# A change to a kernel

A Trainium2 kernel in raw Bass. Each change is traced through the code before it is run; then its result is given, and at the end why.

## The inputs

From the reference program:

~~~python
kernel_name = 'mk_adj_ffn_d1_adj_r2_9f2adb'
~~~

The reference program's inputs, by name, type and shape:

~~~text
x: float32 [2048, 512]
adj: float32 [2048, 2048]
L0_gnn_W_seq: float32 [512, 512]
L0_gnn_a1: float32 [32]
L0_gnn_a2: float32 [32]
L0_gnn_W_out: float32 [512, 512]
L0_gnn_b_out: float32 [512]
L0_ffn_proj: float32 [512, 16]
L0_ffn_C1: float32 [16, 256]
L0_ffn_Win1: float32 [513, 256]
L0_ffn_Wout1: float32 [2048, 256]
L0_ffn_C2: float32 [16, 256]
L0_ffn_Win2: float32 [2049, 256]
L0_ffn_Wout2: float32 [512, 256]
~~~

## The kernel

This version passes the check below. Parts that the changes do not touch are left out, as marked.

~~~python
from contextlib import ExitStack
import concourse.bass as bass
from concourse import mybir
F32 = mybir.dt.float32
F32R = mybir.dt.float32r
BF16 = mybir.dt.bfloat16
F8 = mybir.dt.float8e4
I8 = mybir.dt.int8
I32 = mybir.dt.int32
ALU = mybir.AluOpType
ACT = mybir.ActivationFunctionType
AX = mybir.AxisListType
P = 128
def gat_ffn(nc, x, adj_t, w_seq, a1, a2, w_out, b_out, proj, c1, win1, wout1_t, c2, win2, wout2_t, out):
    N, D = x.shape
    DH = a1.shape[0]
    H = D // DH
    T = N // P
    KD = D // P
    E, R = c1.shape
    KR = R // P
    O = win2.shape[0] - 1
    KO = O // P
    C = 4
    CT = N // C
    EPS = 1e-5
# ... lines 27 to 42 left out
    def up_to(tiles, j):
        return sum(k <= j for k in tiles)
    s1_dram = nc.dram_tensor("s1_rows", [H, N], F32, kind="Internal").ap()
    with ExitStack() as ctx:
# ... lines 47 to 52 left out
        def place(name, shape, dt=F32, over=None):
            size = size_of[dt]
            for n in shape[1:]:
                size *= n
            size = -(-size // 32) * 32
            offset = at[0] if over is None else over
            if over is None:
                at[0] += size
            assert offset + size <= SBUF_END, (name, offset + size - SBUF_END)
            return nc.alloc_sbuf_tensor_at(name, shape, dt, offset=offset)
        ident = place("ident", [P, P])
        ROWS_AT = at[0]
# ... lines 65 to 100 left out
        std = place("std", [P, T])
        rstd = place("rstd", [P, T])
        smax = place("smax", [P, H])
        shifted = place("shifted", [P, 3, T, H])
        HALF = KR * CT
        xn2_lo = place("xn2_lo", [P, KD, CT], F32R, ROWS_AT)
        z1_pre = place("z1_pre", [P, C, KR, CT], F32, ROWS_AT + 2 * 4 * HALF)
        z1_eighths = place("z1_parts", [P, 2 * C, HALF], F32R, ROWS_AT)
        def z1_parts(c):
            first = 0 if isinstance(c, int) and c == 0 else 9 - 3 * c
            return [z1_eighths[:, bass.ds(first + part, 1), :].rearrange("p a n -> p (a n)") for part in range(2)]
        at[0] = SEQ_AT
        STAGE_AT = at[0]
        PIECE = 2 * D
        stage = [place(f"stage{i}", [P, PIECE]) for i in range(2)]
        W_OUT_AT = at[0]
        w_out_hi = place("w_out_hi", [P, KD, D], F32R)
        w_out_lo = place("w_out_lo", [P, KD, D], F32R)
        b_hi = place("b_hi", [1, D], F32R)
        b_lo = place("b_lo", [1, D], F32R)
        ones = place("ones", [1, P], F32R)
        wout2_hi = place("wout2_hi", [P, KR, D], F32R, W_OUT_AT)
        wout2_lo = place("wout2_lo", [P, KR, D], F32R, W_OUT_AT + 4 * KR * D)
# ... lines 124 to 130 stand in the diff
        x2 = place("x2", [P, T, D])
        win1_hi = place("win1_hi", [P, KD, R], F32R)
        win1_lo = place("win1_lo", [P, KD, R], F32R)
        wout1_hi = place("wout1_hi", [P, KR, O], F32R)
        wout1_lo = place("wout1_lo", [P, KR, O], F32R)
        win2_hi = place("win2_hi", [P, KO, R], F32R)
        win2_lo = place("win2_lo", [P, KO, R], F32R)
        a_all = place("a_all", [P, T, 3 * E], F32R)
        u_sb = place("u_sb", [P, T, E])
        c_hl = place("c_hl", [3 * E, 2, R], F32R)
# ... lines 141 to 147 stand in the diff
        rstd2 = place("rstd2", [P, T])
        WORK_AT = at[0]
        hq = [place(f"hq{i}", [P, D]) for i in range(2)]
        h_hi = [place(f"h_hi{i}", [P, KD, P], F32R) for i in range(2)]
        h_lo = [place(f"h_lo{i}", [P, KD, P], F32R) for i in range(2)]
        y_exp = place("y_exp", [P, 2, D])
# ... lines 154 to 164 stand in the diff
        out_rows = place("out_rows", [P, 2, D], F32, STAGE_AT + 4 * KR * CT)
        at[0] = WORK_AT
        z_tmp = place("z_tmp", [P, KR, CT])
        z2_hi = place("z2_hi", [P, KR, CT], F32R)
        z2_lo = place("z2_lo", [P, KR, CT], F32R)
        h_full = [place(f"h_full{i}", [P, CT]) for i in range(2)]
        hr_hi = [place(f"hr_hi{i}", [P, CT], F32R) for i in range(HR)]
        hr_lo = [place(f"hr_lo{i}", [P, CT], F32R) for i in range(HR)]
        a_t = place("a_t", [3 * E, CT], F32R, W_OUT_AT + 8 * KD * D)
        w_out_v = w_out.rearrange("(k p) n -> p k n", p=P)
        wout1_v = wout1_t.rearrange("(k p) n -> p k n", p=P)
        win2_v = win2[0:O, :].rearrange("(k p) n -> p k n", p=P)
        def flat_kn(a):
            return a.rearrange("p k n -> p (k n)")
        pieces = []
        for k in range(0, KD, 2):
            pieces.append((w_out_v[:, k:k + 2, :], flat_kn(w_out_hi[:, k:k + 2, :]), flat_kn(w_out_lo[:, k:k + 2, :])))
        pieces.append((b_out.rearrange("(a n) -> a n", a=1), b_hi[:], b_lo[:]))
        W_OUT_PIECES = len(pieces)
        pieces.append((win1[0:D, :].rearrange("(k p) n -> p k n", p=P), flat_kn(win1_hi[:]), flat_kn(win1_lo[:])))
        WIN1_PIECES = len(pieces)
        for half in range(O // PIECE):
            for k in range(KR):
                o = slice(half * PIECE, (half + 1) * PIECE)
                pieces.append((wout1_v[:, k, o], wout1_hi[:, k, o], wout1_lo[:, k, o]))
        WOUT1_PIECES = len(pieces)
        for k in range(0, KO, PIECE // R):
            o = slice(k, k + PIECE // R)
            pieces.append((win2_v[:, o, :], flat_kn(win2_hi[:, o, :]), flat_kn(win2_lo[:, o, :])))
        WIN2_PIECES = len(pieces)
        pieces.append((wout2_t.rearrange("(k p) n -> p k n", p=P), flat_kn(wout2_hi[:]), flat_kn(wout2_lo[:])))
        def stage_of(n):
            hi = pieces[n][1]
            return stage[n % 2][0:hi.shape[0], 0:hi.shape[1]]
# ... lines 199 to 237 left out
        w_lo_ready = sem("w_lo_ready")
        small_in = sem("small_in")
        small_ready = sem("small_ready")
# ... lines 241 to 256 left out
        xn2_hi_ready = sem("xn2_hi_ready")
        xn2_lo_ready = sem("xn2_lo_ready")
        u_done = sem("u_done")
        u_ready = sem("u_ready")
# ... lines 261 to 264 left out
        var_ready = sem("var_ready")
        var_std_ready = sem("var_std_ready")
        delta_ready = sem("delta_ready")
        root_ready = sem("root_ready")
        a_ready = sem("a_ready")
# ... lines 270 to 294 left out
        def _(sp):
# ... lines 296 to 325 left out
            def load_piece(n):
                if n >= 2:
                    sp.wait_ge(w_lo_ready, n - 1)
                src, slot = pieces[n][0], stage_of(n)
                if len(src.shape) == 3:
                    slot = slot.rearrange("p (k n) -> p k n", k=src.shape[1])
# ... lines 332 to 335 left out
            sp.dma_start(proj_sb[:], proj.rearrange("(k p) n -> p k n", p=P)).then_inc(small_in, 16)
            for k in range(KR):
                sp.dma_start(bias1[:, k:k + 1], win1[D:D + 1, k * P:(k + 1) * P].rearrange("a p -> p a")).then_inc(small_in, 16)
                sp.dma_start(bias2[:, k:k + 1], win2[O:O + 1, k * P:(k + 1) * P].rearrange("a p -> p a")).then_inc(small_in, 16)
# ... lines 340 to 351 left out
            for s in range(3):
                sp.dma_start(c_raw[s * E:(s + 1) * E, 0, :], c1).then_inc(small_in, 16)
                sp.dma_start(c_raw[s * E:(s + 1) * E, 1, :], c2).then_inc(small_in, 16)
# ... lines 355 to 360 left out
                    sp.dma_start(x2[:, q * TQ:(q + 1) * TQ, :], x_view[:, q * TQ:(q + 1) * TQ, :]).then_inc(x2_in[q], 16)
            for n in range(W_OUT_PIECES + T // 2, len(pieces)):
                load_piece(n)
            with sp.Fori(0, T // 2) as tp:
                for i in range(2):
                    sp.wait_ge(o_ready, ONE + 2 * tp + i + 1)
                    sp.sem_inc(sp_passed_waits)
                    sp.dma_start(out_view[bass.ds(2 * tp + i, 1)].rearrange("a p n -> (a p) n"), out_rows[:, i, :])\
                        .then_inc(out_saved[i], 16)
            for i in range(2):
                sp.wait_ge(out_saved[i], 16 + 16 * T // 2)
        TPC = T // C
        SMALL_LOADS = 16 * (1 + 2 * KR + 6)
        FINAL_AT = {3: 0, 4: 1, 5: 2, 6: 3}
# ... lines 375 to 381 stand in the diff
            nc.gpsimd.memset(ident[:], 1.0).then_inc(ident_ready, 1)
            pool.wait_ge(ident_ready, 1)
            nc.gpsimd.affine_select(out=ident[:], in_=ident[:], compare_op=ALU.is_equal, fill=0.0, base=0,
                                    pattern=[[-1, P]], channel_multiplier=1).then_inc(ident_ready, 1)
            pool.wait_ge(smax_ready, 1)
            nc.gpsimd.partition_all_reduce(guard[:], smax[:], P, bass.bass_isa.ReduceOp.max).then_inc(guard_ready, 1)
            def cut_pos(h, j):
                if j not in POS_ON_POOL:
                    return
                if j % GROUP == min(k for k in POS_ON_POOL if k // GROUP == j // GROUP) % GROUP:
                    pool.wait_ge(bank_passed, BANKS * (NG * h + j // GROUP + 1))
                pool.wait_ge(neg_cut, SIGNS + T * h + j + 1)
                m = masks[j % RING]
                nc.gpsimd.tensor_tensor(m[:, 1, :].bitcast(I32), edges[:, j, :].bitcast(I32), m[:, 0, :].bitcast(I32),
                                        ALU.subtract).then_inc(pos_pool, 1)
            def combine(h):
                pool.wait_ge(scale_ready, h + 1)
                nc.gpsimd.tensor_tensor(scaled[:], sums[:, :, :, 0:DH], scale_n[:].unsqueeze(3).to_broadcast([P, T, 2, DH]),
                                        ALU.mult).then_inc(scaled_ready, 1)
                pool.wait_ge(scaled_ready, h + 1)
                nc.gpsimd.tensor_tensor(hidden[:, :, bass.ds(DH * h, DH)], scaled[:, :, 0, :], scaled[:, :, 1, :],
                                        ALU.add).then_inc(head_done, 1)
            def lo_piece(n):
                pool.wait_ge(w_hi_ready, n + 1)
                nc.gpsimd.tensor_tensor(pieces[n][2], stage_of(n), pieces[n][1].bitcast(F32), ALU.subtract)\
                    .then_inc(w_lo_ready, 1)
# ... lines 408 to 410 left out
                if is_last:
                    for n in range(W_OUT_PIECES):
                        lo_piece(n)
                else:
                    for j in range(GROUP):
                        cut_pos(h + 1, j)
                    combine(h)
            pool.wait_ge(edges_ready, T)
            for j in range(GROUP):
                cut_pos(0, j)
            with pool.Fori(0, H - 1) as h:
                head(h, False)
            head(H - 1, True)
            nc.gpsimd.iota(k_int[:], pattern=[[1, E]], base=1, channel_multiplier=0).then_inc(k_ready, 1)
# ... lines 425 to 431 stand in the diff
        @block.scalar
        def _(act):
            act.sem_inc(seq_ready, ONE)
            act.sem_inc(gate2_ready, ONE)
            act.sem_inc(h_full_ready, ONE)
            act.wait_ge(dve_step, T + 1 + T)
            nc.scalar.activation(std[:], mean_var[:, :, 1], ACT.Sqrt).then_inc(std_ready, 1)
            def copy_xn_t(t, i):
                act.wait_ge(xn_turned, t + 1)
                act.wait_ge(proj_done, t + 1)
                nc.scalar.activation(xn_t[i][:].rearrange("p k n -> p (k n)"), psum[i][:, :], ACT.Copy).then_inc(xn_t_ready, 1)
            def adj_tile(tp, i):
                act.wait_ge(adj_in[i], 16 * tp + 16)
                nc.scalar.activation(edges[:, bass.ds(2 * tp + i, 1), :].rearrange("p a n -> p (a n)"), adj_stage[:, i, :],
# ... lines 446 to 509 left out
            def project_quarter(q):
                with act.Fori(q * TPC // 2, (q + 1) * TPC // 2 - (q == C - 1)) as tp:
                    for i in range(2):
                        t = 2 * tp + i
                        copy_h_hi(t + 1, 1 - i)
                        exp_y(t, i)
                        if q > 0:
                            copy_xn2_hi(t - TPC, i, P * (t - q * TPC))
                if q == C - 1:
                    copy_h_hi(T - 1, 1)
                    for i in range(2):
                        exp_y(T - 2 + i, i)
                        copy_xn2_hi(T - 2 + i - TPC, i, P * (TPC - 2 + i))
            def deviation(q):
                act.wait_ge(var2_ready, q + 1)
                ts = slice(q * TPC, (q + 1) * TPC)
                nc.scalar.activation(std2[:, ts], mean_var2[:, ts, 1], ACT.Sqrt).then_inc(std2_ready, 1)
            def norm_quarter(q):
                for t in range(TPC):
                    copy_xn2_hi(q * TPC + t, t % 2, t * P)
# ... lines 530 to 549 stand in the diff
            for q in range(C):
                if q > 1:
# ... lines 552 to 563 stand in the diff
                n += 1
            def copy_a_t(c):
                act.wait_ge(a_turned, c + 1)
                nc.scalar.activation(a_t[:], psum[0][0:3 * E, :], ACT.Copy).then_inc(a_t_ready, 1)
            def chunk(c, first, is_last):
                for o in range(KO):
                    n = KO * c + o
                    act.wait_ge(h_done, n + 1)
                    act.wait_ge(h_split, n + 1)
                    nc.scalar.activation(h_full[o % 2][:], psum[1 + o % 3][:, :], ACT.Gelu).then_inc(h_full_ready, 1)
                    if o in GATE2_AT:
                        k = GATE2_AT[o]
                        act.wait_ge(gate2_done, KR * c + k + 1)
                        if k == 0:
                            act.wait_ge(z2_tmp_ready, ONE + KR * c)
# ... lines 579 to 586 stand in the diff
                chunk(c, False, False)
            chunk(C - 1, False, True)
        @block.vector
        def _(dve):
            dve.sem_inc(s12_ready, ONE)
            steps = [0]
            def step(instruction):
                steps[0] += 1
                instruction.then_inc(dve_step, 1)
                dve.wait_ge(dve_step, steps[0])
            for q in range(4):
                dve.wait_ge(x_in[q], 16)
                with dve.Fori(q * TQ, (q + 1) * TQ) as t:
                    nc.vector.bn_stats(stats[:, bass.ds(t, 1), :].rearrange("p a s -> p (a s)"),
                                       x_rows[:, bass.ds(t, 1), :].rearrange("p a s -> p (a s)")).then_inc(dve_step, 1)
# ... lines 602 to 606 left out
            step(nc.vector.tensor_scalar(mean_var[:, :, 1], mean_var[:, :, 1], EPS, None, ALU.add))
            dve.wait_ge(std_ready, 1)
            step(nc.vector.reciprocal(rstd[:], std[:]))
            dve.wait_ge(w_seq_in, 16)
            dve.wait_ge(a_in, 32)
            for s in range(2):
                step(nc.vector.tensor_tensor(
                    wa_prod[:, s].rearrange("p k (h d) -> p (k h) d", d=DH),
                    w_seq_sb[:].rearrange("p k (h d) -> p (k h) d", d=DH),
                    a12[:, s:s + 1, :].to_broadcast([P, KD * H, DH]), ALU.mult))
            for s in range(2):
                nc.vector.tensor_reduce(wa[:, :, s * H:(s + 1) * H], wa_prod[:, s].rearrange("p k (h d) -> p k h d", d=DH),
                                        AX.X, ALU.add).then_inc(wa_ready, 1)
            def norm(t, i):
                nc.vector.tensor_scalar(xn[i][:], x_rows[:, bass.ds(t, 1), :].rearrange("p a s -> p (a s)"),
                                        mean_var[:, bass.ds(t, 1), 0:1].rearrange("p a s -> p (a s)"),
                                        rstd[:, bass.ds(t, 1)], ALU.subtract, ALU.mult).then_inc(xn_ready, 1)
# ... lines 624 to 628 left out
            norm(0, 0)
            norm(1, 1)
            with dve.Fori(0, T // 2 - 1) as tp:
                for i in range(2):
                    dve.wait_ge(xn_turned, 2 * tp + i + 1)
                    norm(2 * tp + i + 2, i)
# ... lines 635 to 639 left out
            nc.vector.tensor_reduce(smax[:], s2_all.rearrange("p t h -> p h t"), AX.X, ALU.max).then_inc(smax_ready, 1)
            nc.vector.tensor_scalar(neg_s2[:], s2_all, -1.0, None, ALU.mult).then_inc(shifted_ready, 1)
            dve.wait_ge(guard_ready, 1)
            guard_bc = guard[:].unsqueeze(1).to_broadcast([P, T, H])
            nc.vector.tensor_tensor(shifted[:, 0], s2_all, guard_bc, ALU.subtract).then_inc(shifted_ready, 1)
            step(nc.vector.tensor_tensor(shifted[:, 1], s1_all, guard_bc, ALU.add))
# ... lines 646 to 649 left out
            def split_values(h, i, base):
# ... lines 651 to 655 left out
                nc.vector.tensor_tensor(
                    weighted[:, :, :, 0:DH], seq[:, :, bass.ds(DH * h, DH)].unsqueeze(2).to_broadcast([P, T, 2, DH]),
                    wt.unsqueeze(3).to_broadcast([P, T, 2, DH]), ALU.mult).then_inc(dve_step, 1)
# ... lines 659 to 662 left out
                nc.vector.tensor_tensor(r, w, v[:, :, 0, :], ALU.subtract).then_inc(dve_step, 1)
# ... lines 664 to 666 left out
                nc.vector.tensor_tensor(v[:, :, 2, :], r, v[:, :, 1, :], ALU.subtract).then_inc(vals_ready, 1)
            def cut(h, i, j):
# ... lines 669 to 671 left out
                if j in SIGN_ON_DVE:
                    dve.wait_ge(neg_cut, T * h + j + 1)
                    nc.vector.tensor_scalar(g, s1_bc[i][:], neg_s2[:, j, bass.ds(h, 1)], EDGE, ALU.is_lt, ALU.mult)\
# ... lines 675 to 684 left out
            def empty_banks(h, base):
                dve.wait_ge(head_done, ONE + h)
                for b in range(BANKS):
                    dve.wait_ge(bank_passed, BANKS * (2 + NG * h + NG - 1) + b + 1)
                    nc.vector.tensor_reduce(
                        sums[:, b * Q_PER_BANK:(b + 1) * Q_PER_BANK].rearrange("p q s d -> p (q s) d"),
                        psum[b][:, 0:2 * Q_PER_BANK * SIDE].rearrange("p (g a d) -> p g d a", a=PART, d=DV),
                        AX.X, ALU.add).then_inc(bank_free, 1)
                dve.wait_ge(bank_free, BANKS * (h + 2))
                rs = row_scale[:, :, bass.ds(h, 1), :].rearrange("p t a s -> p t (a s)")
                nc.vector.tensor_tensor(den2[:], sums[:, :, :, DH], rs, ALU.mult).then_inc(dve_step, 1)
                dve.wait_ge(dve_step, base + 1)
                nc.vector.tensor_reduce(den[:], den2[:], AX.X, ALU.add).then_inc(dve_step, 1)
                dve.wait_ge(dve_step, base + 2)
                nc.vector.reciprocal(rden[:], den[:]).then_inc(dve_step, 1)
                dve.wait_ge(dve_step, base + 3)
                nc.vector.tensor_tensor(scale_n[:], rs, rden[:].unsqueeze(2).to_broadcast([P, T, 2]), ALU.mult)\
# ... lines 702 to 734 left out
            nc.vector.tensor_tensor(scaled[:], sums[:, :, :, 0:DH], scale_n[:].unsqueeze(3).to_broadcast([P, T, 2, DH]),
                                    ALU.mult).then_inc(scaled_ready, 1)
            dve.wait_ge(scaled_ready, H)
            nc.vector.tensor_tensor(hidden[:, :, DH * (H - 1):DH * H], scaled[:, :, 0, :], scaled[:, :, 1, :], ALU.add)\
                .then_inc(head_done, 1)
            dve.wait_ge(head_done, ONE + H)
            nc.vector.memset(ones[:].bitcast(F32), 1.0).then_inc(small_ready, 1)
            def small_parts():
                dve.wait_ge(small_in, SMALL_LOADS)
                nc.vector.tensor_copy(c_hl[:], c_raw[:]).then_inc(small_ready, 1)
                dve.wait_ge(small_ready, 2)
                nc.vector.tensor_tensor(c_hl[2 * E:3 * E], c_raw[2 * E:3 * E], c_hl[2 * E:3 * E].bitcast(F32), ALU.subtract)\
                    .then_inc(small_ready, 1)
            def cut_h_lo(t, i):
                dve.wait_ge(h_hi_ready, t + 1)
                nc.vector.tensor_tensor(flat_kn(h_lo[i][:]), psum[i][:, :], flat_kn(h_hi[i][:]).bitcast(F32), ALU.subtract)\
                    .then_inc(h_lo_ready, 1)
            def add_x(t, i):
# ... lines 753 to 755 left out
                nc.vector.scalar_tensor_tensor(out=x_plus[:, i, :], in0=psum[2 + i][:, :], scalar=0.0, in1=row,
                                               op0=ALU.max, op1=ALU.add).then_inc(x_plus_ready, 1)
                dve.wait_ge(y_exp_ready, t + 1)
                dve.wait_ge(x_plus_ready, 2 + t + 1)
                nc.vector.scalar_tensor_tensor(out=row, in0=y_exp[:, i, :], scalar=-1.0, in1=x_plus[:, i, :],
                                               op0=ALU.add, op1=ALU.add).then_inc(x2_ready, 1)
                dve.wait_ge(x2_ready, 2 + t + 1)
                nc.vector.bn_stats(stats2[:, bass.ds(t, 1), :].rearrange("p a s -> p (a s)"), row).then_inc(stats2_ready, 1)
            def norm(n, i):
                dve.wait_ge(xn2_turned, n + 1)
                nc.vector.tensor_scalar(xn2[i][:], x2[:, bass.ds(n, 1), :].rearrange("p a s -> p (a s)"),
                                        mean_var2[:, bass.ds(n, 1), 0:1].rearrange("p a s -> p (a s)"),
                                        rstd2[:, bass.ds(n, 1)], ALU.subtract, ALU.mult).then_inc(xn2_ready, 1)
            def cut_xn2_lo(n, i, column):
                dve.wait_ge(xn2_hi_ready, n + 1)
                nc.vector.tensor_tensor(
                    xn2_lo[:, :, bass.ds(column, P)], psum[4 + i][:, :].rearrange("p (k n) -> p k n", k=KD),
                    xn2_hi[:, :, bass.ds(column, P)].bitcast(F32), ALU.subtract)\
                    .then_inc(xn2_lo_ready, 1)
            def project_quarter(q):
                dve.wait_ge(x2_in[q], 16)
# ... lines 777 to 785 stand in the diff
                if q == C - 1:
                    cut_h_lo(T - 1, 1)
                    for i in range(2):
                        norm(T - 2 + i - TPC, i)
                        add_x(T - 2 + i, i)
                        cut_xn2_lo(T - 2 + i - TPC, i, P * (TPC - 2 + i))
            def moments(q):
                dve.wait_ge(stats2_ready, (q + 1) * TPC)
                for t in range(q * TPC, (q + 1) * TPC):
                    nc.vector.bn_aggr(mean_var2[:, t, :], stats2[:, t, :]).then_inc(mean_var2_ready, 1)
                dve.wait_ge(mean_var2_ready, (q + 1) * TPC)
                ts = slice(q * TPC, (q + 1) * TPC)
                nc.vector.tensor_scalar(mean_var2[:, ts, 1], mean_var2[:, ts, 1], EPS, None, ALU.add).then_inc(var2_ready, 1)
# ... lines 799 to 868 stand in the diff
            dve.sem_inc(x_plus_ready, 2)
            dve.sem_inc(x2_ready, 2)
            cut_h_lo(0, 0)
# ... lines 872 to 890 stand in the diff
                                               scalar=bias1[:, k:k + 1], in1=psum[0][:, :],
                                               op0=ALU.add, op1=ALU.mult).then_inc(z1_tmp_ready, 1)
            def split_z1(c):
                hi, lo = z1_parts(c)
                dve.wait_ge(z1_tmp_ready, KR * (c + 1))
                nc.vector.tensor_copy(hi, z_tmp[:].rearrange("p k n -> p (k n)")).then_inc(z1_hi_ready, 1)
                dve.wait_ge(z1_hi_ready, c + 1)
                nc.vector.tensor_tensor(lo, z_tmp[:].rearrange("p k n -> p (k n)"), hi.bitcast(F32), ALU.subtract).then_inc(z1_ready, 1)
            def start_z2(c):
                dve.wait_ge(gate2_ready, ONE + KR * (c + 1))
                dve.wait_ge(h_used, HR + KO * (c + 1))
                for k in range(KR):
                    nc.vector.scalar_tensor_tensor(out=z_tmp[:, k, :], in0=psum[4 + k][:, :], scalar=bias2[:, k:k + 1],
                                                   in1=gate2[:, k, :], op0=ALU.add, op1=ALU.mult).then_inc(z2_tmp_ready, 1)
            def split_z2(c):
                dve.wait_ge(z2_tmp_ready, ONE + KR * (c + 1))
                dve.wait_ge(o_done, ONE + TPC * c)
                nc.vector.tensor_copy(z2_hi[:], z_tmp[:]).then_inc(z2_hi_ready, 1)
                dve.wait_ge(z2_hi_ready, c + 1)
                nc.vector.tensor_tensor(z2_lo[:], z_tmp[:], z2_hi[:].bitcast(F32), ALU.subtract).then_inc(z2_ready, 1)
            def rows_out(c, t):
                n = TPC * c + t
                dve.wait_ge(o_done, ONE + n + 1)
                dve.wait_ge(out_saved[t % 2], 16 + 16 * ((TPC // 2) * c + t // 2))
                nc.vector.tensor_tensor(out_rows[:, t % 2, :], psum[6 + t % 2][:, :],
                                        x2[:, bass.ds(n, 1), :].rearrange("p a s -> p (a s)"), ALU.add).then_inc(o_ready, 1)
            def split_h(c, o):
                n = KO * c + o
                dve.wait_ge(h_full_ready, ONE + n + 1)
                dve.wait_ge(h_used, n + 1)
                nc.vector.tensor_copy(hr_hi[o % HR][:], h_full[o % 2][:]).then_inc(h_hi_cut, 1)
                dve.wait_ge(h_hi_cut, n + 1)
                nc.vector.tensor_tensor(hr_lo[o % HR][:], h_full[o % 2][:], hr_hi[o % HR][:].bitcast(F32), ALU.subtract)\
                    .then_inc(h_split, 1)
            def chunk(c, first, is_last):
                if not first:
                    dve.wait_ge(z1_ready, c + 1)
                    start_z2(c - 1)
                for o in range(KO):
                    split_h(c, o)
                    if o == 0 and not first:
                        split_z2(c - 1)
# ... lines 933 to 939 stand in the diff
                            dve.wait_ge(z1_ready, c + 1)
                            if not first:
                                dve.wait_ge(z2_ready, c)
                        start_z1(c + 1, k)
                        if k == KR - 1:
                            split_z1(c + 1)
            dve.sem_inc(h_split, 2)
            dve.sem_inc(z2_tmp_ready, ONE)
            dve.sem_inc(o_ready, ONE)
            dve.wait_ge(z1_pre_ready, KR * C)
            for k in range(KR):
                start_z1(0, k)
            split_z1(0)
            chunk(0, True, False)
            with dve.Fori(1, C - 1) as c:
                chunk(c, False, False)
            chunk(C - 1, False, True)
            start_z2(C - 1)
            split_z2(C - 1)
            for t in range(TPC):
                rows_out(C - 1, t)
        @block.tensor
        def _(pe):
# ... lines 963 to 1039 left out
            def turn_xn2(n, i):
                pe.wait_ge(xn2_ready, n + 1)
                pe.wait_ge(xn2_lo_ready, n + 1)
# ... lines 1043 to 1045 left out
            def project_quarter(q):
                with pe.Fori(q * TPC // 2, (q + 1) * TPC // 2 - (q == C - 1)) as tp:
                    for i in range(2):
# ... lines 1049 to 1051 left out
                        if q > 0:
                            turn_xn2(t - TPC, i)
                if q == C - 1:
                    turn_h(T - 1, 1, 16 * (T // 2))
                    for i in range(2):
                        out_project(T - 2 + i, i)
                        turn_xn2(T - 2 + i - TPC, i)
            def z1_pre_part(q, r):
                left, right = (win1_hi, win1_lo), (xn2_hi, xn2_lo)
                if KR * q + r > 0:
                    pe.wait_ge(z1_pre_ready, KR * q + r)
                for k in range(KD):
                    for l, s in HI_LO:
                        rhs = (xn2_hi, xn2_lo)[s][:, k, :]
# ... lines 1066 to 1078 stand in the diff
                           start=(k == 0), stop=False)
# ... lines 1080 to 1085 stand in the diff
            pe.sem_inc(xn2_turned, 2)
            pe.sem_inc(xn2_lo_ready, 2)
            pe.wait_ge(bank_free, BANKS * (H + 1))
            turn_h(0, 0, 16)
            pe.wait_ge(w_lo_ready, W_OUT_PIECES)
# ... lines 1091 to 1103 stand in the diff
                for t in range(TPC):
                    m = nc.tensor.transpose(psum[0][0:3 * E, t * P:(t + 1) * P], a_col[:, t, :], ident[:])
                m.then_inc(a_turned, 1)
            def gate(which, r, done):
                mm(psum[0][:, :], c_hl[:, which, r * P:(r + 1) * P], a_t[:], start=True, stop=True).then_inc(done, 1)
            def gate1(c, r):
                if r == 0:
                    pe.wait_ge(a_t_ready, c + 1)
                else:
                    pe.wait_ge(z1_tmp_ready, KR * c + r)
                gate(0, r, gate1_done)
            def final(c, t):
                pe.wait_ge(z2_ready, c + 1)
                pe.wait_ge(o_ready, ONE + TPC * c + max(t - 1, 0))
# ... lines 1118 to 1123 left out
            def chunk(c, first, is_last):
                z1 = [part.rearrange("p (k n) -> p k n", k=KR) for part in z1_parts(c)]
                def up(o):
# ... lines 1127 to 1129 left out
                    if first and o % (PIECE // P) == 0:
                        pe.wait_ge(w_lo_ready, WIN1_PIECES + KR * (o // (PIECE // P) + 1))
# ... lines 1132 to 1138 left out
                def down(o):
# ... lines 1140 to 1142 left out
                    if first and o % (PIECE // R) == 0:
                        pe.wait_ge(w_lo_ready, WOUT1_PIECES + o // (PIECE // R) + 1)
# ... lines 1145 to 1152 left out
                for o in range(2, KO):
                    up(o)
                    down(o - 2)
                    if o in FINAL_AT and not first:
# ... lines 1157 to 1177 left out
            pe.wait_ge(w_lo_ready, len(pieces))
            with pe.Fori(1, C - 1) as c:
                chunk(c, False, False)
            chunk(C - 1, False, True)
            for t in range(TPC):
                final(C - 1, t)
# ... lines 1184 to 1186 left out
def kernel(**inputs):
# ... lines 1188 to 1193 left out
    for name in _INS:
# ... lines 1195 to 1197 left out
        args.append(nc.dram_tensor(f"in_{name}_dram", a.shape, _mybir.dt.from_np(a.dtype), kind="ExternalInput").ap())
    n, d = inputs['x'].shape
    args.append(nc.dram_tensor("out_0_dram", (n, d), _mybir.dt.float32, kind="ExternalOutput").ap())
# ... lines 1201 to 1203 left out
~~~

## The check

Each version is built for the chip and then run in the instruction-level simulator with its race detector on. The run must end, and the outputs must be finite and agree with the reference within bounds. A version can fail by a data race, a semaphore race, a deadlock, NaN or inf, wrong values, a read of memory that it has not written, or a refusal by the build. The simulator fills memory that was never written with NaN and refuses most reads of bytes that still belong to an earlier tile.

## Change 1, to the kernel above

~~~diff
--- before.py
+++ after.py
@@ -124,7 +124,7 @@
         proj_sb = place("proj_sb", [P, KD, E])
         bias1 = place("bias1", [P, KR])
         bias2 = place("bias2", [P, KR])
-        keep = place("keep", [P, T // 2, E])
+        keep = place("keep", [P, T, E])
         c_raw = place("c_raw", [3 * E, 2, R])
         assert at[0] <= EDGES_AT
         at[0] = EDGES_AT
@@ -141,7 +141,7 @@
         k_int = place("k_int", [P, E], I32)
         k_row = place("k_row", [P, E])
         inv_k = place("inv_k", [P, E])
-        col = {n: place(f"col_{n}", [P, T // 2]) for n in ("sum", "mean", "var", "std", "rstd", "max", "support", "tau")}
+        col_all = {n: place(f"col_{n}", [P, T]) for n in ("sum", "mean", "var", "std", "rstd", "max", "support", "tau")}
         stats2 = place("stats2", [P, T, 6])
         mean_var2 = place("mean_var2", [P, T, 2])
         std2 = place("std2", [P, T])
@@ -154,11 +154,16 @@
         x_plus = place("x_plus", [P, 2, D])
         xn2 = [place(f"xn2_{i}", [P, D]) for i in range(2)]
         xn2_hi = place("xn2_hi", [P, KD, CT], F32R)
-        TH = T // 2
-        ENT = 4 * TH * E
-        ent_names = ("z", "sq", "rest", "sorted", "sorted2", "cum", "cum2", "mean",
-                     "msq", "root", "tau", "pick", "a")
-        ent = {n: place(f"ent_{n}", [P, TH, E], F32, WORK_AT + 4 * KR * CT + ENT * i) for i, n in enumerate(ent_names)}
+        ENT_TILES = (range(0, T // C), range(T // C, T))
+        ENT_AT_BYTE = (ROWS_AT + 5 * 4 * HALF, WORK_AT + 4 * KR * CT)
+        ent, col = [], []
+        for part, tiles in enumerate(ENT_TILES):
+            e = {}
+            for i, n in enumerate(("z", "sq", "rest", "sorted", "cum", "mean", "msq", "root", "tau", "pick")):
+                e[n] = place(f"ent{part}_{n}", [P, len(tiles), E], F32, ENT_AT_BYTE[part] + 4 * E * len(tiles) * i)
+            e["sorted2"], e["cum2"], e["a"] = e["sq"], e["rest"], e["mean"]
+            ent.append(e)
+            col.append({n: col_all[n][:, tiles[0]:tiles[-1] + 1] for n in col_all})
         HR = 4
         a_col = place("a_col", [P, T // C, 3 * E], F32, W_OUT_AT + 8 * KD * D + 4 * CT)
         gate2 = place("gate2", [P, KR, CT], F32, STAGE_AT)
@@ -375,7 +380,8 @@
         GATE2_AT = {7: 0, 8: 1}
         TURN_A_AT = 9
         GATE1_AT = {11: 0, 13: 1}
-        ENT_AT = (1, 4, 7)
+        ENT_AT = (0, 2, 4, 6)
+        ENT_ROOT_AT = (1, 5)
         @block.gpsimd
         def _(pool):
             pool.sem_inc(head_done, ONE)
@@ -425,7 +431,7 @@
             for n in range(W_OUT_PIECES, len(pieces)):
                 lo_piece(n)
             for c in range(C):
-                pool.wait_ge(a_ready, (c * TPC) // TH + 1)
+                pool.wait_ge(a_ready, min(c, 1) + 1)
                 if c > 0:
                     pool.wait_ge(a_turned, c)
                 nc.gpsimd.tensor_copy(a_col[:], a_all[:, c * TPC:(c + 1) * TPC, :].bitcast(F32)).then_inc(a_col_ready, 1)
@@ -530,20 +536,18 @@
             def z1_pre_quarter(q):
                 for k in range(KR):
                     if k == 1:
-                        if q == C - 1:
-                            ent_root(0, 1)
-                        act.wait_ge(u_done, q + 1)
+                        act.wait_ge(u_done, 2 * (q + 1))
                         nc.scalar.activation(u_sb[:, q * TPC:(q + 1) * TPC, :].rearrange("p t e -> p (t e)"),
                                              psum[7][:, 0:TPC * E], ACT.Copy).then_inc(u_ready, 1)
                     act.wait_ge(z1_pre_done, KR * q + k + 1)
                     nc.scalar.activation(z1_pre[:, q, k, :], psum[6][:, :], ACT.Copy).then_inc(z1_pre_ready, 1)
-            def ent_root(half, which):
+            def ent_root(part, which):
                 if which == 0:
-                    act.wait_ge(var_ready, half + 1)
-                    nc.scalar.activation(col["std"][:], col["var"][:], ACT.Sqrt).then_inc(var_std_ready, 1)
+                    act.wait_ge(var_ready, part + 1)
+                    nc.scalar.activation(col[part]["std"], col[part]["var"], ACT.Sqrt).then_inc(var_std_ready, 1)
                 else:
-                    act.wait_ge(delta_ready, half + 1)
-                    nc.scalar.activation(ent["root"][:], ent["msq"][:], ACT.Sqrt).then_inc(root_ready, 1)
+                    act.wait_ge(delta_ready, part + 1)
+                    nc.scalar.activation(ent[part]["root"][:], ent[part]["msq"][:], ACT.Sqrt).then_inc(root_ready, 1)
             act.sem_inc(y_low_ready, 2)
             copy_h_hi(0, 0)
             n = W_OUT_PIECES
@@ -552,12 +556,14 @@
                     z1_pre_quarter(q - 2)
                 project_quarter(q)
                 deviation(q)
+                if q == 2:
+                    ent_root(0, 0)
+                    ent_root(0, 1)
                 for _ in range(2):
                     hi_piece(n)
                     n += 1
             z1_pre_quarter(C - 2)
             norm_quarter(C - 1)
-            ent_root(0, 0)
             z1_pre_quarter(C - 1)
             while n < len(pieces):
                 hi_piece(n)
@@ -579,8 +585,8 @@
                         nc.scalar.activation(gate2[:, k, :], psum[0][:, :], ACT.Copy).then_inc(gate2_ready, 1)
                     if o == TURN_A_AT and not is_last:
                         copy_a_t(c + 1)
-                    if first and o in (ENT_AT[0] + 1, ENT_AT[1] + 1):
-                        ent_root(1, (ENT_AT[0] + 1, ENT_AT[1] + 1).index(o))
+                    if first and o in ENT_ROOT_AT:
+                        ent_root(1, ENT_ROOT_AT.index(o))
             copy_a_t(0)
             chunk(0, True, False)
             with act.Fori(1, C - 1) as c:
@@ -777,9 +783,9 @@
                 with dve.Fori(q * TPC // 2, (q + 1) * TPC // 2 - (q == C - 1)) as tp:
                     for i in range(2):
                         t = 2 * tp + i
-                        cut_h_lo(t + 1, 1 - i)
                         if q > 0:
                             norm(t - TPC, i)
+                        cut_h_lo(t + 1, 1 - i)
                         add_x(t, i)
                         if q > 0:
                             cut_xn2_lo(t - TPC, i, P * (t - q * TPC))
@@ -799,70 +805,76 @@
                 dve.wait_ge(std2_ready, q + 1)
                 nc.vector.reciprocal(rstd2[:, ts], std2[:, ts]).then_inc(rstd2_ready, 1)
                 dve.wait_ge(rstd2_ready, q + 1)
-            e = {n: v[:] for n, v in ent.items()}
-            flat = {n: v[:].rearrange("p t e -> p (t e)") for n, v in ent.items()}
             ent_steps = [0]
             def step(instruction):
                 ent_steps[0] += 1
                 instruction.then_inc(ent_step, 1)
                 dve.wait_ge(ent_step, ent_steps[0])
             def over_e(a):
-                return a.unsqueeze(2).to_broadcast([P, TH, E])
-            def over_t(a):
-                return a.unsqueeze(1).to_broadcast([P, TH, E])
+                return a.unsqueeze(2).to_broadcast([P, a.shape[1], E])
+            def over_t(a, part):
+                return a.unsqueeze(1).to_broadcast([P, len(ENT_TILES[part]), E])
+            def views(part):
+                e = {n: v[:] for n, v in ent[part].items()}
+                return e, {n: v.rearrange("p t e -> p (t e)") for n, v in e.items()}, col[part]
             def ent_constants():
                 dve.wait_ge(k_ready, 1)
                 step(nc.vector.tensor_copy(k_row[:], k_int[:]))
                 step(nc.vector.memset(keep[:], 1.0))
                 step(nc.vector.reciprocal(inv_k[:], k_row[:]))
                 step(nc.vector.memset(keep[:, :, 0:1], 0.0))
-            def ent_norm(half):
-                dve.wait_ge(u_ready, TH // TPC * (half + 1))
-                u = u_sb[:, half * TH:(half + 1) * TH, :]
-                step(nc.vector.tensor_reduce(col["sum"][:], u, AX.X, ALU.add))
-                step(nc.vector.tensor_scalar(col["mean"][:], col["sum"][:], 1.0 / E, None, ALU.mult))
-                step(nc.vector.tensor_tensor(e["z"], u, over_e(col["mean"][:]), ALU.subtract))
+            def ent_norm(part):
+                e, _, col = views(part)
+                dve.wait_ge(u_ready, (1, C)[part])
+                u = u_sb[:, ENT_TILES[part][0]:ENT_TILES[part][-1] + 1, :]
+                step(nc.vector.tensor_reduce(col["sum"], u, AX.X, ALU.add))
+                step(nc.vector.tensor_scalar(col["mean"], col["sum"], 1.0 / E, None, ALU.mult))
+                step(nc.vector.tensor_tensor(e["z"], u, over_e(col["mean"]), ALU.subtract))
                 step(nc.vector.tensor_tensor(e["sq"], e["z"], e["z"], ALU.mult))
-                step(nc.vector.tensor_reduce(col["sum"][:], e["sq"], AX.X, ALU.add))
-                nc.vector.tensor_scalar(col["var"][:], col["sum"][:], 1.0 / E, EPS, ALU.mult, ALU.add).then_inc(var_ready, 1)
-            def ent_sort(half):
-                dve.wait_ge(var_std_ready, half + 1)
-                step(nc.vector.reciprocal(col["rstd"][:], col["std"][:]))
-                step(nc.vector.tensor_tensor(e["z"], e["z"], over_e(col["rstd"][:]), ALU.mult))
+                step(nc.vector.tensor_reduce(col["sum"], e["sq"], AX.X, ALU.add))
+                nc.vector.tensor_scalar(col["var"], col["sum"], 1.0 / E, EPS, ALU.mult, ALU.add).then_inc(var_ready, 1)
+            def ent_sort(part):
+                e, _, col = views(part)
+                dve.wait_ge(var_std_ready, part + 1)
+                step(nc.vector.reciprocal(col["rstd"], col["std"]))
+                step(nc.vector.tensor_tensor(e["z"], e["z"], over_e(col["rstd"]), ALU.mult))
                 step(nc.vector.tensor_scalar(e["z"], e["z"], 0.5, None, ALU.mult))
-                step(nc.vector.tensor_reduce(col["max"][:], e["z"], AX.X, ALU.max))
-                step(nc.vector.tensor_tensor(e["z"], e["z"], over_e(col["max"][:]), ALU.subtract))
-                for t in range(TH):
+                step(nc.vector.tensor_reduce(col["max"], e["z"], AX.X, ALU.max))
+                step(nc.vector.tensor_tensor(e["z"], e["z"], over_e(col["max"]), ALU.subtract))
+                for t in range(len(ENT_TILES[part])):
                     i = nc.vector.max(e["sorted"][:, t, 0:8], e["z"][:, t, :])
                 step(i)
-                for t in range(TH):
+                for t in range(len(ENT_TILES[part])):
                     i = nc.vector.match_replace(e["rest"][:, t, :], e["sorted"][:, t, 0:8], e["z"][:, t, :], -1e30)
                 step(i)
-                for t in range(TH):
+                for t in range(len(ENT_TILES[part])):
                     i = nc.vector.max(e["sorted"][:, t, 8:16], e["rest"][:, t, :])
                 step(i)
+            def ent_delta(part):
+                e, flat, col = views(part)
                 step(nc.vector.tensor_tensor(e["sorted2"], e["sorted"], e["sorted"], ALU.mult))
-                kf = keep[:].rearrange("p t e -> p (t e)")
+                kf = keep[:, 0:len(ENT_TILES[part])].rearrange("p t e -> p (t e)")
                 step(nc.vector.tensor_tensor_scan(flat["cum"], kf, flat["sorted"], 0.0, ALU.mult, ALU.add))
                 step(nc.vector.tensor_tensor_scan(flat["cum2"], kf, flat["sorted2"], 0.0, ALU.mult, ALU.add))
-                step(nc.vector.tensor_tensor(e["mean"], e["cum"], over_t(inv_k[:]), ALU.mult))
-                step(nc.vector.tensor_tensor(e["msq"], e["cum2"], over_t(inv_k[:]), ALU.mult))
+                step(nc.vector.tensor_tensor(e["mean"], e["cum"], over_t(inv_k[:], part), ALU.mult))
+                step(nc.vector.tensor_tensor(e["msq"], e["cum2"], over_t(inv_k[:], part), ALU.mult))
                 step(nc.vector.tensor_tensor(e["cum"], e["mean"], e["mean"], ALU.mult))
                 step(nc.vector.tensor_tensor(e["msq"], e["msq"], e["cum"], ALU.subtract))
-                step(nc.vector.tensor_tensor(e["msq"], over_t(inv_k[:]), e["msq"], ALU.subtract))
+                step(nc.vector.tensor_tensor(e["msq"], over_t(inv_k[:], part), e["msq"], ALU.subtract))
                 nc.vector.tensor_scalar(e["msq"], e["msq"], 0.0, None, ALU.max).then_inc(delta_ready, 1)
-            def ent_values(half):
-                dve.wait_ge(root_ready, half + 1)
+            def ent_values(part):
+                e, _, col = views(part)
+                dve.wait_ge(root_ready, part + 1)
                 step(nc.vector.tensor_tensor(e["tau"], e["mean"], e["root"], ALU.subtract))
                 step(nc.vector.tensor_tensor(e["sq"], e["tau"], e["sorted"], ALU.is_le))
-                step(nc.vector.tensor_reduce(col["support"][:], e["sq"], AX.X, ALU.add))
-                step(nc.vector.tensor_tensor(e["pick"], over_t(k_row[:]), over_e(col["support"][:]), ALU.is_equal))
+                step(nc.vector.tensor_reduce(col["support"], e["sq"], AX.X, ALU.add))
+                step(nc.vector.tensor_tensor(e["pick"], over_t(k_row[:], part), over_e(col["support"]), ALU.is_equal))
                 step(nc.vector.tensor_tensor(e["pick"], e["pick"], e["tau"], ALU.mult))
-                step(nc.vector.tensor_reduce(col["tau"][:], e["pick"], AX.X, ALU.add))
-                step(nc.vector.tensor_tensor(e["z"], e["z"], over_e(col["tau"][:]), ALU.subtract))
+                step(nc.vector.tensor_reduce(col["tau"], e["pick"], AX.X, ALU.add))
+                step(nc.vector.tensor_tensor(e["z"], e["z"], over_e(col["tau"]), ALU.subtract))
                 step(nc.vector.tensor_scalar(e["z"], e["z"], 0.0, None, ALU.max))
                 step(nc.vector.tensor_tensor(e["a"], e["z"], e["z"], ALU.mult))
-                a = a_all[:, half * TH:(half + 1) * TH, :]
+                a = a_all[:, ENT_TILES[part][0]:ENT_TILES[part][-1] + 1, :]
                 step(nc.vector.tensor_copy(a[:, :, 0:E], e["a"]))
                 step(nc.vector.tensor_copy(a[:, :, 2 * E:3 * E], e["a"]))
                 nc.vector.tensor_tensor(a[:, :, E:2 * E], e["a"], a[:, :, 0:E].bitcast(F32), ALU.subtract).then_inc(a_ready, 1)
@@ -872,19 +884,20 @@
             for q in range(C):
                 project_quarter(q)
                 moments(q)
-                if q == 0:
+                if q == 1:
                     small_parts()
                     ent_constants()
+                if q == 2:
+                    ent_norm(0)
+                    ent_sort(0)
+                    ent_delta(0)
+                    ent_values(0)
             last = (C - 1) * TPC
-            for i in range(2):
-                norm(last + i, i)
-            ent_norm(0)
-            for t in range(2, TPC + 2):
-                cut_xn2_lo(last + t - 2, t % 2, (t - 2) * P)
-                if t < TPC:
-                    norm(last + t, t % 2)
-            ent_sort(0)
-            ent_values(0)
+            norm(last, 0)
+            for t in range(TPC):
+                if t + 1 < TPC:
+                    norm(last + t + 1, (t + 1) % 2)
+                cut_xn2_lo(last + t, t % 2, t * P)
             def start_z1(c, k):
                 dve.wait_ge(gate1_done, KR * c + k + 1)
                 nc.vector.scalar_tensor_tensor(out=z_tmp[:, k, :], in0=z1_pre[:, bass.ds(c, 1), k, :].rearrange("p a n -> p (a n)"),
@@ -933,7 +946,7 @@
                     if o in FINAL_AT and not first:
                         rows_out(c - 1, FINAL_AT[o])
                     if first and o in ENT_AT:
-                        (ent_norm, ent_sort, ent_values)[ENT_AT.index(o)](1)
+                        (ent_norm, ent_sort, ent_delta, ent_values)[ENT_AT.index(o)](1)
                     if o in GATE1_AT and not is_last:
                         k = GATE1_AT[o]
                         if k == 0:
@@ -1066,13 +1079,9 @@
                         m = mm(psum[6][:, :], left[l][:, k, r * P:(r + 1) * P], rhs, start=(k == 0 and l == s),
                                stop=(k == KD - 1 and s == 1))
                 m.then_inc(z1_pre_done, 1)
-            def first_factor(q):
-                pe.wait_ge(xn2_lo_ready, 2 + (q + 1) * TPC)
-                pe.wait_ge(w_lo_ready, WIN1_PIECES)
-                z1_pre_part(q, 0)
-                if q > 0:
-                    pe.wait_ge(u_ready, q)
-                for t in range(TPC):
+            def scores(q, tiles):
+                for t in tiles:
+                    pe.wait_ge(xn2_lo_ready, 2 + q * TPC + t + 1)
                     column = slice(t * P, (t + 1) * P)
                     for k in range(KD):
                         mm(psum[7][:, t * E:(t + 1) * E], xn2_hi[:, k, column].bitcast(F32), proj_sb[:, k, :],
@@ -1080,6 +1089,16 @@
                         m = mm(psum[7][:, t * E:(t + 1) * E], xn2_lo[:, k, column].bitcast(F32), proj_sb[:, k, :],
                                start=False, stop=(k == KD - 1))
                 m.then_inc(u_done, 1)
+            def first_factor(q):
+                pe.wait_ge(w_lo_ready, WIN1_PIECES)
+                if q == 0:
+                    pe.wait_ge(small_in, SMALL_LOADS)
+                else:
+                    pe.wait_ge(u_ready, q)
+                scores(q, range(TPC - 1))
+                pe.wait_ge(xn2_lo_ready, 2 + (q + 1) * TPC)
+                z1_pre_part(q, 0)
+                scores(q, [TPC - 1])
                 z1_pre_part(q, 1)
             pe.sem_inc(h_lo_ready, 2)
             pe.sem_inc(y_done, 2)
@@ -1091,13 +1110,12 @@
             pe.wait_ge(small_ready, 1)
             for q in range(C):
                 project_quarter(q)
-                if q == 0:
-                    pe.wait_ge(small_ready, 3)
-                else:
+                if q > 0:
                     first_factor(q - 1)
             for t in range(TPC):
                 turn_xn2((C - 1) * TPC + t, t % 2)
             first_factor(C - 1)
+            pe.wait_ge(small_ready, 3)
             def turn_a(c):
                 pe.wait_ge(a_col_ready, c + 1)
                 pe.sem_inc(pe_passed_waits)
~~~

### Trace

1. Hunks in order.
- `keep` goes from `T // 2` to `T` tiles; `col` becomes `col_all`, `T` wide.
- `ent`: one 13-buffer set becomes two 10-buffer sets (tiles 0..T/C-1 and the rest), with `sorted2`/`cum2`/`a` aliased on `sq`/`rest`/`mean`. Part 0 moves to `ROWS_AT + 5*4*HALF`.
- `ENT_AT` gets four entries; `ENT_ROOT_AT` is new.
- Pool: `a_ready` threshold `min(c, 1) + 1`.
- ACT: `u_done` threshold doubled; part 0 roots move to q == 2; part 1 roots use `ENT_ROOT_AT`.
- DVE: `norm` goes ahead of `cut_h_lo`; functions take a part; `ent_delta` is split off; part 0 runs after `moments(2)`; the tail loop is reordered; `small_parts` and `ent_constants` move to q == 1.
- PE: `scores` is split off and called twice per quarter; it waits on `small_in`; the `small_ready` 3 wait moves later.

2. Sizes. `psum[i][:, :]` reshaped by KD gives D = 512, and `psum[6][:, :]` copied into CT columns gives CT = 512, so N = 2048, T = 16, TPC = 4, KD = 4. `GATE1_AT` and `GATE2_AT` give KR = 2, and `sorted[:, t, 8:16]` gives E = 16. `HALF` = 1024. O is taken as 2048 (KO = 16).

3. Does `keep` break `assert at[0] <= EDGES_AT`? From SEQ_AT: stage 8192, w_out 16384, b 4096, ones 512, proj_sb 256, biases 64, `keep` now 1024, `c_raw` 2048: 32576 bytes. A seq of [P, 16, 512] fp32 takes 32768, so it fits if EDGES_AT follows that; the line is left out. `col_all` adds 8 × 32 = 256 bytes, and the total against SBUF_END cannot be formed.

4. Part 0 overlay. Bytes are ROWS_AT + 20480 up to 20480 + 10·256 = 23040. `z1_pre` starts at +8192 with 4096 per quarter, so quarter 3 is 20480..24576: it overlaps. Can ACT write `z1_pre[:, 3]` before DVE finishes with part 0? ACT waits `z1_pre_done` ≥ 7, PE's `z1_pre_part(3, 0)` waits `xn2_lo_ready` ≥ 18, and the last of those increments comes from `cut_xn2_lo(15)`, after `ent_values(0)` on DVE's strict FIFO queue. Ordered. `xn2_lo` (0..8192) and quarters 0 to 2 lie below 20480. Earlier tenants of the row area stand in left-out lines.

5. Part 1 overlay: WORK_AT + 4096 for 10·12·64 = 7680 bytes, ending at 11776. `z2_hi` and `z2_lo` occupy 4096..12288, so `h_full` is not reached. `h_hi`/`h_lo` of the projection share those bytes; DVE passes `wait_ge(z1_pre_ready, KR * C)` before chunk 0, and PE's last projections precede that. `split_z2(0)` comes in chunk 1, after `ent_values(1)` on DVE.

6. Aliases. `sq` is last read by the sum in `ent_norm`; `sorted2` is written in `ent_delta`, read by the second scan, and `sq` is rewritten in `ent_values`. `rest` is last read by the second `max`, which is stepped; then `cum2` writes it. `mean` is last read for `tau`; `a` is written afterwards. No value is lost.

7. Does the earlier `a_ready` let Pool clobber a live buffer? `a_col` sits at `W_OUT_AT + 8*KD*D + 4*CT`, exactly over `b_lo`, and `project_quarter(3)` still uses the bias. `a_ready` = 1 now fires before that quarter. Pool's copy, however, follows `lo_piece(n)` for every piece, each waiting `w_hi_ready` ≥ n + 1. Pieces: 3 + 1 + 4 + 4 + 1 = 13. ACT makes 3..10 in the four quarters; 11 and 12 come from `while n < len(pieces)`, after `z1_pre_quarter(C - 1)` waited for `z1_pre_done` = 8, hence after PE's last output projection. This suspicion is closed by `lo_piece` standing ahead of the copy.

8. Semaphore counts. `m.then_inc(u_done, 1)` stands outside the loop, so each quarter gives 2: ACT waits 2, 4, 6, 8. Every `then_inc` comes from PE in program order. The next quarter's bank 7 write waits `u_ready` ≥ q. For q = 0: scores on tiles 0..2, `z1_pre_part(0, 0)`, tile 3, `z1_pre_part(0, 1)`. ACT copies k = 0, waits `u_done` 2, then `z1_pre_done` 2. There is no circular wait. Within bank 7, tile t's start clears `has_written` for the bank, as the Trainium skill's PSUM page states, but earlier tiles' sums are complete and data stays.

9. `scores` reads `xn2_hi`, `xn2_lo` and `proj_sb`. The lo wait is 2 + 4q + t + 1, exactly past tile t given the preset of 2; `cut_xn2_lo` itself waits for hi. `proj_sb` is covered by `small_in` ≥ 16·11 = 176, the full total of all loads. `c_hl` is first used in `gate`, after the moved `small_ready` 3 wait.

10. Next quarter overwriting `xn2_lo`: the cut of tile 4 waits `xn2_hi_ready`, reached after `turn_xn2(4)`, which PE issues after `first_factor(0)`; the TensorE page states matmuls complete in program order. ACT's own wait in `copy_xn2_hi` is left out.

11. q == 2 handshake. DVE: `moments(2)` waits `std2_ready` 3 from `deviation(2)`; ACT then waits `var_ready` 1. DVE `ent_norm(0)` needs `u_ready` 1, produced by ACT's `z1_pre_quarter(0)` at the start of q = 2, whose PE work follows `project_quarter(1)`. `first_factor(0)` needs `w_lo_ready` 4; piece 3 is made at q = 0. ACT root 0, DVE sort and delta, ACT root 1, DVE values: each side waits on something already issued.

12. `norm` before `cut_h_lo`: `norm(n)` waits `xn2_turned` ≥ n + 1 with preset 2, so turn n - 2, from an earlier PE trip. Tail: norm 12, norm 13, cut 12, norm 14 (needs turn 12), cut 13, norm 15 (needs turn 13, which needs cut 11), cut 14, cut 15. PE turn 14 needs cut 12, already issued. It drains.

13. Chunk 0: DVE norm at o = 0, ACT root after gelu 1, sort at o = 2, delta at 4, ACT root after gelu 5, values at 6. Gelu 5 needs `h_split` 6, less preset 2, so split 3: done before delta. `split_h(6)` needs gelu 6, after root 2, which needs delta at o = 4. No cycle. Pool's c = 1 copy waits `a_ready` 2, after part 1 filled tiles 4..15; c = 0 needs tiles 0..3, all in part 0.

14. Operands: the new `col` entries are APs over contiguous column slices; `keep[:, 0:len]` flattens cleanly; `over_e` takes the width from its argument; local `col` in each function comes from `views`, which reads the outer list. DVE operands here are SBUF only, starting at partition 0.

15. Weighed: no printed line yields a fault. The riskiest new access is the early `a_ready` against `b_lo` under `a_col`, closed by `lo_piece` waits on `w_hi_ready`; next is part 0 over `z1_pre[:, 3]`, closed by `xn2_lo_ready` 18. What remains is the unformed space total and left-out tenants of the row area. The forecast is that the version passes.

Verdict before the run: it passes the check (chance of passing: 82 in 100).

### Result

The version passed the check.

## Why change 1 passed

A near version failed with a data race:

~~~text
RaceCondition: Single-core race (core 0)
READ(xn2_hi_147) without proper synchronization with prior op WRITE(xn2_hi_147) which is Activation instruction #312, but this READ is only synchronized with Activation instructions through #308.
Prior Instruction I-1071 : ACT Activation out=[dt.float32r@xn2_hi_147_set:R[Activation_tmp_1069][[2048, 128], [512, 4], [1, 128]]] in=[dt.float32@bank5_set:[[512, 128], [1, 512]], 0, 1, 0] func=ActivationFunctionType.Copy  update:S[xn2_hi_ready]++1
[cut]
~~~

From that version to this one:

~~~diff
--- before.py
+++ after.py
@@ -1097,4 +1097,5 @@
                     pe.wait_ge(u_ready, q)
                 scores(q, range(TPC - 1))
+                pe.wait_ge(xn2_lo_ready, 2 + (q + 1) * TPC)
                 z1_pre_part(q, 0)
                 scores(q, [TPC - 1])
~~~

The easiest place to break was the split of `first_factor`. Before the change it began with `pe.wait_ge(xn2_lo_ready, 2 + (q + 1) * TPC)`, which covered everything after it. Now `scores(q, range(TPC - 1))` runs first and waits tile by tile. For q = 0 its last wait is 2 + 0 + 2 + 1 = 5, which covers only tiles 0 to 2.

`z1_pre_part(q, 0)` then takes `rhs = (xn2_hi, xn2_lo)[s][:, k, :]`, all four tiles. The wait kept directly before it asks for 6, so `cut_xn2_lo` of tile 3 is done. That cut itself runs only after `dve.wait_ge(xn2_hi_ready, n + 1)`, so one semaphore covers both `xn2_hi` and `xn2_lo`.

The near version lacks exactly this line. Its message reports a read of `xn2_hi` unsynchronized with ACT #312, a copy of 4 × 128 columns from bank5 through a register address, with order known only through #308. Bank 5 means an odd tile, and the register places it in a `Fori`, so likely the copy of a quarter's tile 3 while `z1_pre_part` reads. The reading instruction is not named in what is printed.

The rule comes from the message: a read must be ordered after the write of every byte it takes.

The trace in hindsight. The forecast was right. The deciding point was only partly reached: step 9 checks what `scores` reads, tile by tile, but not the full-width read in `z1_pre_part`. Step 8 lists "scores on tiles 0..2, z1_pre_part(0, 0), tile 3" without the wait of 6 between the first two. Step 4 does use that wait, at q = 3 with 2 + 16 = 18, but to protect `z1_pre`, not `xn2_hi`; step 15 therefore names other risks as the greatest.

Steps 3, 4 and 10 leaned on left-out lines, and O = 2048 in step 2 was assumed. The pass settles for the simulator the space total and the earlier tenants of the row area. The chip was not run.

To carry over. When one wait at the head of a block is split into per-tile waits, check each later read in the block for its full width: a consumer that takes all tiles still needs the wait for the last one.
